# A change to a kernel

A Trainium2 kernel in raw Bass. Each change is traced through the code before it is run; then its result is given, and at the end why.

## The inputs

The reference program's inputs, by name, type and shape:

~~~text
L0_attn_x: float32 [4, 1024, 128]
L0_attn_W_qkv_v: float32 [32, 128]
L0_attn_W_qkv_u: float32 [384, 32]
L0_attn_W_o_v: float32 [32, 128]
L0_attn_W_o_u: float32 [128, 32]
L0_ffn_gate_w1: float32 [128, 128]
L0_ffn_gate_b1: float32 [128]
L0_ffn_gate_w2: float32 [8, 128]
L0_ffn_gate_b2: float32 [8]
L0_ffn_W1: float32 [512, 128]
L0_ffn_b1: float32 [512]
L0_ffn_W2: float32 [128, 512]
L0_ffn_b2: float32 [128]
L0_ffn_TW1: float32 [8, 512, 128]
L0_ffn_Tb1: float32 [8, 512]
L0_ffn_TW2: float32 [8, 128, 512]
L0_ffn_Tb2: float32 [8, 128]
L1_attn_Wq: float32 [128, 128]
L1_attn_Wk: float32 [128, 128]
L1_attn_Wv: float32 [128, 128]
L1_ffn_Wqkv: float32 [6, 128, 3072]
L1_ffn_q_scale: float32 [6, 64]
L1_ffn_k_scale: float32 [6, 64]
L1_ffn_Wo: float32 [6, 1024, 128]
L1_ffn_ln_g: float32 [6, 128]
L1_ffn_ln_b: float32 [6, 128]
L1_ffn_W1: float32 [6, 128, 682]
L1_ffn_b1: float32 [6, 682]
L1_ffn_W2: float32 [6, 341, 128]
L1_ffn_b2: float32 [6, 128]
~~~

## The kernel

This version passes the check below. Parts that the changes do not touch are left out, as marked.

~~~python
from contextlib import ExitStack
import concourse.bass as bass
import numpy as np
from concourse import mybir
F32 = mybir.dt.float32
BF16 = mybir.dt.bfloat16
ALU = mybir.AluOpType
ACT = mybir.ActivationFunctionType
AX_X = mybir.AxisListType.X
P = 128
BATCH, SEQ, DIM = 4, 1024, 128
TOKENS = BATCH * SEQ
TILES = TOKENS // P
TPB = SEQ // P
CH = 512
CHUNKS = TOKENS // CH
HEADS = 16
HD = DIM // HEADS
RANK = 32
FF, EXPERTS = 512, 8
DEPTH, DH, WIN = 6, 64, 32
INNER = HEADS * DH
# ... lines 23 to 29 left out
GH = 4
GROUPS = BATCH * HEADS // GH
SM_SCALE = 1.0 / float(np.sqrt(np.float32(HD)))
FIRST = 1
def ds(start, n):
    return bass.ds(start, n)
# ... lines 36 to 65 left out
def build(nc, A, out_dram):
    with ExitStack() as whole:
        def keep(name, shape, dt=F32):
            return whole.enter_context(nc.sbuf_tensor(name, shape, dt))
        XT = keep("XT", [P, TOKENS])
# ... lines 71 to 88 left out
        with ExitStack() as ctx:
            vals = ctx.enter_context(nc.sbuf_tensor("a1_vals", [P, TILES, HEADS, HD + 1], F32))
            attn = ctx.enter_context(nc.sbuf_tensor("a1_attn", [P, TILES, DIM], F32))
            project(nc, A, "a1", XT, X0, vals, q_parts, k_parts, low_rank=True)
            attention(nc, A, "a1", vals, attn, q_parts, k_parts, ident, causal=False)
            finish(nc, A, "a1", XT, X0, attn, ident, ones, eps, low_rank=True)
        expert_ffn(nc, A, XT, X0, ones, eps)
        with ExitStack() as ctx:
            vals = ctx.enter_context(nc.sbuf_tensor("a2_vals", [P, TILES, HEADS, HD + 1], F32))
            attn = ctx.enter_context(nc.sbuf_tensor("a2_attn", [P, TILES, DIM], F32))
            project(nc, A, "a2", XT, X0, vals, q_parts, k_parts, low_rank=False)
            attention(nc, A, "a2", vals, attn, q_parts, k_parts, ident, causal=True)
            finish(nc, A, "a2", XT, X0, attn, ident, ones, eps, low_rank=False)
        XS = keep("XS", [P, BATCH * (SEQ + 1)])
        windowed(nc, A, XT, ident, ones, eps, XS)
        last_norm(nc, XT, XS, ones, eps, out_dram)
def project(nc, A, tag, XT, X0, vals, q_parts, k_parts, low_rank):
    with ExitStack() as ctx:
        def sb(name, shape, dt=F32):
            return ctx.enter_context(nc.sbuf_tensor(f"{tag}p_{name}", shape, dt))
# ... lines 109 to 114 left out
        rest = sb("rest", [P, 2, 2, CH])
        p_src = ctx.enter_context(nc.psum_tensor(f"{tag}p_psrc", [P, CH], F32))
        p_qk = ctx.enter_context(nc.psum_tensor(f"{tag}p_pqk", [P, 2, CH], F32))
        p_v = ctx.enter_context(nc.psum_tensor(f"{tag}p_pv", [P, 4, DIM], F32))
# ... lines 119 to 122 left out
        with nc.Block() as block:
# ... lines 124 to 142 left out
            def _(pe):
                pe.wait_ge(weights, 32 if low_rank else 48)
                with pe.Fori(0, CHUNKS) as c:
# ... lines 146 to 155 left out
                    for t in range(4):
                        mm = nc.tensor.matmul(p_v[:, t, :], src[:, t * P:(t + 1) * P],
                                              w[:, 2 * DIM:3 * DIM], start=True, stop=True)
                    mm.then_inc(v_ready, 1)
            @block.scalar
            def _(act):
                with act.Fori(0, CHUNKS) as c:
                    if low_rank:
                        act.wait_ge(down, c + 1 + FIRST)
                        act.wait_ge(v_ready, c + FIRST)
                        nc.scalar.copy(src[:, :], p_src[0:RANK, :]).then_inc(src_ready, 1)
                    else:
                        act.wait_ge(v_ready, c + FIRST)
                        nc.scalar.copy(src[:, :], XT[:, ds(c * CH + X0, CH)]).then_inc(src_ready, 1)
                    act.wait_ge(v_ready, c + 1 + FIRST)
                    nc.scalar.copy(vals[:, ds(c * 4, 4), :, 0:HD],
                                   p_v[:, :, :].rearrange("p t (h d) -> p t h d", h=HEADS)).then_inc(v_kept, 1)
            @block.vector
            def _(dve):
                ones_col = vals[:, :, :, HD:HD + 1].rearrange("p t h o -> p (t h) o")
                nc.vector.memset(ones_col, 1.0)
                for c in range(CHUNKS):
                    for s in range(2):
# ... lines 179 to 184 left out
                        nc.vector.tensor_tensor(rest[:, s, 0, :], p_qk[:, s, :], part[:, s, 0, :],
                                                ALU.subtract).then_inc(rest1, 1)
                        dve.wait_ge(rest1, n + 1 + FIRST)
                        nc.vector.tensor_copy(part[:, s, 1, :], rest[:, s, 0, :]).then_inc(second, 1)
                        dve.wait_ge(second, n + 1 + FIRST)
                        nc.vector.tensor_tensor(part[:, s, 2, :], rest[:, s, 0, :], part[:, s, 1, :],
                                                ALU.subtract).then_inc(third, 1)
def attention(nc, A, tag, vals, attn, q_parts, k_parts, ident, causal):
    with ExitStack() as ctx:
        def sb(name, shape, dt=F32):
            return ctx.enter_context(nc.sbuf_tensor(f"{tag}_{name}", shape, dt))
        sem = semaphores(nc, ctx, f"{tag}")
        QS = sb("QS", [P, 2, GH, SEQ], BF16)
        KS = sb("KS", [P, 2, GH, SEQ], BF16)
        KZ = sb("KZ", [P, 2, GH, SEQ], BF16)
        V = [sb(f"V{i}", [P, TPB, GH, 32]) for i in range(2)]
# ... lines 201 to 209 left out
        p_s = ctx.enter_context(nc.psum_tensor(f"{tag}_ps", [P, 2, 2, CH], F32))
        p_m = ctx.enter_context(nc.psum_tensor(f"{tag}_pm", [P, 2, CH], F32))
        p_o = ctx.enter_context(nc.psum_tensor(f"{tag}_po", [P, CH], F32))
        p_t = ctx.enter_context(nc.psum_tensor(f"{tag}_pt", [P, 4, GH, 32], F32))
# ... lines 214 to 231 left out
        with nc.Block() as block:
# ... lines 233 to 249 left out
            def _(pool):
                nc.gpsimd.memset(KS[:, :, :, :], 0.0).then_inc(zeroed, 1)
                nc.gpsimd.memset(V[0][:, :, :, :], 0.0).then_inc(v_ready, 1)
                nc.gpsimd.memset(V[1][:, :, :, :], 0.0).then_inc(v_ready, 1)
                pool.wait_ge(v_ready, 2 + FIRST)
                with pool.Fori(0, GROUPS // 2) as i:
                    for par in range(2):
# ... lines 257 to 260 left out
                        nc.gpsimd.tensor_copy(V[par][:, :, :, 0:HD + 1], src).then_inc(v_ready, 1)
            @block.vector
            def _(dve):
# ... lines 264 to 290 left out
                def keep_out(g, half):
                    u = g * 2 + half
                    dve.wait_ge(weighted, g * NS + ends[half] + 1 + FIRST)
                    dve.wait_ge(o_turned, u + FIRST)
                    nc.vector.tensor_copy(osum[:, :], p_o[:, :]).then_inc(o_kept, 1)
# ... lines 296 to 311 left out
                with dve.Fori(0, GROUPS // 2) as i:
                    for par in range(2):
# ... lines 314 to 316 left out
                        for s in range(NS):
                            if s == ends[0] + 2:
                                keep_out(g, 0)
# ... lines 320 to 326 left out
                        keep_out(g, 1)
                        normalise(g, 1, pos)
            @block.tensor
            def _(pe):
                pe.wait_ge(cast, 1 + FIRST)
                def max_chunk(k, g, par):
# ... lines 333 to 339 left out
                    mm = nc.tensor.matmul(out, QS[:, par, h, qt * P:(qt + 1) * P],
                                          KZ[:, par, h, kc * CH:kc * CH + width], start=True, stop=True)
                    if diag:
                        mm = nc.tensor.matmul(p_m[:, k % 2, width - P:width], cmaskb[:, 0, :],
                                              cmaskb[:, 1, :], start=False, stop=True, skip_group_check=True)
                    mm.then_inc(maxima, 1)
# ... lines 346 to 350 left out
                def score(s, g, par, pair):
                    hq, kt, c0 = steps[s]
                    pe.wait_ge(exped, (g * (2 * NS) + (2 * s + pair - 1 if s else 0)) + FIRST)
                    for e in range(2):
# ... lines 355 to 357 left out
                        mm = nc.tensor.matmul(p_s[:, pair, e, c0:CH], KS[:, par, h, kt * P:(kt + 1) * P],
                                              QS[:, par, h, q0:(hq + 1) * CH], start=True, stop=True)
                        if diag:
                            mm = nc.tensor.matmul(p_s[:, pair, e, c0:c0 + P], cmaskb[:, 0, :],
                                                  cmaskb[:, 2, :], start=False, stop=True,
                                                  skip_group_check=True)
                    mm.then_inc(scores, 1)
                def weigh(s, g, par):
# ... lines 366 to 371 left out
                    for h in range(GH):
                        mm = nc.tensor.matmul(p_o[32 * h:32 * h + 32, c0:CH], V[par][:, kt, h, :],
                                              probs[:, s % 2, h, c0:CH], start=kt == 0, stop=s in ends,
                                              skip_group_check=True)
                    mm.then_inc(weighted, 1)
                def turn_out(u, maxima_before):
# ... lines 378 to 380 left out
                    for t in range(4):
                        mm = nc.tensor.transpose(p_t[:, t, :, :].rearrange("p h d -> p (h d)"),
                                                 osum[:, t * P:(t + 1) * P], ident[:, :])
                    mm.then_inc(o_turned, 1)
# ... lines 385 to 390 left out
                with pe.Fori(0, GROUPS // 2) as i:
# ... lines 392 to 415 left out
            def _(act):
# ... lines 417 to 423 left out
                with act.Fori(0, GROUPS // 2) as i:
# ... lines 425 to 438 left out
def finish(nc, A, tag, XT, X0, attn, ident, ones, eps, low_rank):
    with ExitStack() as ctx:
        def sb(name, shape, dt=F32):
            return ctx.enter_context(nc.sbuf_tensor(f"{tag}f_{name}", shape, dt))
# ... lines 443 to 449 left out
        p_t = ctx.enter_context(nc.psum_tensor(f"{tag}f_pt", [P, CH], F32))
        p_low = ctx.enter_context(nc.psum_tensor(f"{tag}f_plow", [P, CH], F32))
        p_y = ctx.enter_context(nc.psum_tensor(f"{tag}f_py", [P, CH], F32))
# ... lines 453 to 457 left out
        with nc.Block() as block:
# ... lines 459 to 464 left out
            def _(pe):
                if low_rank:
                    pe.wait_ge(weights, 32)
                with pe.Fori(0, CHUNKS) as c:
                    pe.wait_ge(staged, c + 1 + FIRST)
                    pe.wait_ge(ln["resid"], c + FIRST)
                    for t in range(4):
                        mm = nc.tensor.transpose(p_t[:, t * P:(t + 1) * P], stage[:, t * P:(t + 1) * P],
                                                 ident[:, :])
                    mm.then_inc(t_done, 1)
# ... lines 475 to 483 left out
            def _(act):
                with act.Fori(0, CHUNKS) as c:
                    if low_rank:
                        act.wait_ge(t_done, c + 1 + FIRST)
                        nc.scalar.copy(turned[:, :], p_t[:, :]).then_inc(t_kept, 1)
                        act.wait_ge(low_done, c + 1 + FIRST)
                        nc.scalar.copy(low[:, :], p_low[0:RANK, :]).then_inc(low_kept, 1)
                    layer_norm_act(nc, act, stat, sd, eps, ln, c)
            @block.vector
            def _(dve):
                with dve.Fori(0, CHUNKS) as c:
# ... lines 495 to 503 left out
def expert_ffn(nc, A, XT, X0, ones, eps):
    WC = 2 * FF + FF // P + 1
    B1, B2 = 2 * FF, 2 * FF + FF // P
    with ExitStack() as ctx:
        def sb(name, shape, dt=F32):
            return ctx.enter_context(nc.sbuf_tensor(f"ffn_{name}", shape, dt))
# ... lines 510 to 518 left out
        hid = sb("hid", [P, CH])
# ... lines 520 to 528 left out
        p_y = ctx.enter_context(nc.psum_tensor("ffn_py", [P, CH], F32))
# ... lines 530 to 535 left out
        with nc.Block() as block:
# ... lines 537 to 543 left out
            def _(pe):
                pe.wait_ge(weights, 96)
                with pe.Fori(0, BATCH) as b:
# ... lines 547 to 558 left out
                    for half in range(2):
# ... lines 560 to 570 left out
                        for f in range(4):
                            mm = nc.tensor.matmul(p_y[:, :], merged[:, FF + f * P:FF + (f + 1) * P],
                                                  u[:, f, :], start=f == 0, stop=f == 3)
                        mm.then_inc(y_done, 1)
                        layer_norm_pe(nc, pe, stat, ones, resid, sq, ln, b * 2 + half)
            @block.scalar
            def _(act):
                act.wait_ge(weights, 96)
                with act.Fori(0, BATCH) as b:
                    for half in range(2):
# ... lines 581 to 583 left out
                        nc.scalar.activation(hid[:, :], p_h[:, :], ACT.Relu, bias=gb1[:, 0:1],
# ... lines 585 to 593 left out
            def _(dve):
                dve.wait_ge(weights, 96)
                with dve.Fori(0, BATCH) as b:
# ... lines 597 to 621 left out
def windowed(nc, A, XT, ident, ones, eps, XS):
    PAIR = 2 * P
    PPL = TOKENS // PAIR
    PPB = SEQ // PAIR
    PAIRS = DEPTH * PPL
    BCOLS = SEQ + 1
    KCH = [(0, P), (P, 2 * P), (2 * P, DI)]
    QH = 4
    with ExitStack() as ctx:
        def sb(name, shape, dt=F32):
            return ctx.enter_context(nc.sbuf_tensor(f"w_{name}", shape, dt))
# ... lines 633 to 646 left out
        headsum = sb("headsum", [P, 2, WIN])
# ... lines 648 to 656 left out
        kT = sb("kT", [P, 8, WIN + PAIR])
        n2 = sb("n2", [P, 2, PAIR])
        nrm = sb("nrm", [P, 4, HEADS])
        rn0 = sb("rn0", [P, 4, HEADS])
        rnh = sb("rnh", [P, 4, HEADS])
        rn = sb("rn", [P, 4, HEADS])
        hi = sb("hi", [P, 2, HEADS], BF16)
        mid = sb("mid", [P, 2, HEADS], BF16)
        rest = sb("rest", [P, 2, HEADS])
        three = sb("three", [P, 2, 8, HEADS])
        rkb = sb("rkb", [P, PAIR], BF16)
        rqs = sb("rqs", [P, 2, QH, 4])
        mx = sb("mx", [P, 4, 2 * QH])
        nm = sb("nm", [P, 4, 2, QH])
        den = sb("den", [P, 4, 2 * QH])
        rden = sb("rden", [P, 4, 2 * QH])
        probs = sb("probs", [P, 4, 2, QH, 2 * WIN])
        probsT = sb("probsT", [P, 4, 2, QH, 2, WIN])
        V = sb("V", [P, 2, INNER])
        Vp = sb("Vp", [P, 2, INNER])
        oT = sb("oT", [P, HEADS // 2, 2, P])
# ... lines 678 to 682 left out
        gl = sb("gl", [P, 3, PAIR])
        hid = sb("hid", [P, 3, PAIR])
        p_a = ctx.enter_context(nc.psum_tensor("w_pa", [P, 4, CH], F32))
        p_r = [ctx.enter_context(nc.psum_tensor(f"w_pr{j}", [P, 2, PAIR], F32)) for j in range(3)]
        p_c = ctx.enter_context(nc.psum_tensor("w_pc", [P, 2, PAIR], F32))
        UNIT_BANK = (p_r[2], p_r[0], p_r[1], p_r[2], p_r[0], p_r[1], p_r[2], p_r[0])
        N2_BANK = p_r[1]
        T_BANK = p_r[2]
        F_BANK = (p_r[0], p_r[1], p_r[2])
        RK_BANK = (p_r[0], p_r[1], p_r[2], p_r[0])
        V_BANK = (p_r[1], p_r[2], p_r[0], p_r[1])
        ORDER = (0, 2, 1, 3)
        SWAP = [(x + 16) % 32 for x in range(32)]
        FFN = (("g", 0, 0, 0), ("g", 1, 0, 1), ("g", 2, 1, 0), ("a", 2, 1, 1), ("a", 0, 2, 0), ("a", 1, 2, 1))
# ... lines 697 to 703 stand in the diff
        S = {k: sem(k, 0) for k in LOADS}
# ... lines 705 to 712 stand in the diff
            *(f"{k}{g}" for k in ("mx", "nm", "ex", "den", "rden", "pn", "pt") for g in range(4)))})
        S["x2"] = sem("x2", FIRST + PPL)
        def col(m):
            return m % PPL * PAIR + m % PPL // PPB
        with nc.Block() as block:
            @block.sync
            def _(sp):
                sp.dma_start(rot[:, :, :], A["c_rot"]).then_inc(S["consts"], 16)
                sp.dma_start(ksum[:, :, :], A["c_wmask"]).then_inc(S["consts"], 16)
                sp.dma_start(qT[:, 0:4, :], A["c_headcast"]).then_inc(S["consts"], 16)
                sp.dma_start(headsum[:, :, :], A["c_headsum"]).then_inc(S["consts"], 16)
                for dst, name in ((notfirst, "c_notfirst"), (center, "c_center"), (scales, "w_scales")):
                    sp.dma_start(dst[:, :], A[name]).then_inc(S["consts"], 16)
# ... lines 726 to 738 left out
                def carry_v(m):
                    sp.wait_ge(S["valued"], m + FIRST)
                    sp.dma_start(Vp[0:WIN, 0, :], V[P - WIN:P, 1, :]).then_inc(S["vcarry"], 16)
                def shift_v(m):
                    sp.wait_ge(S["vk1"], m + 1 + FIRST)
                    sp.dma_start(Vp[WIN:P, 0, :], V[0:P - WIN, 0, :]).then_inc(S["vshift"], 16)
                    sp.dma_start(Vp[0:WIN, 1, :], V[P - WIN:P, 0, :]).then_inc(S["vshift"], 16)
                    sp.wait_ge(S["vk3"], m + 1 + FIRST)
                    sp.dma_start(Vp[WIN:P, 1, :], V[0:P - WIN, 1, :]).then_inc(S["vshift"], 16)
                load_k(0), load_q(0), load_v(0), load_o(0), load_1(0), load_2(0)
                sp.wait_ge(S["cleared"], 1 + FIRST)
                for l in range(DEPTH):
# ... lines 751 to 763 left out
                    with sp.Fori(0, PPL - 3) as i:
# ... lines 765 to 777 left out
            def _(pool):
                for tile in (V, Vp):
                    nc.gpsimd.memset(tile[:, :, :], 0.0)
                nc.gpsimd.memset(three[:, :, :, :], 0.0)
# ... lines 782 to 815 left out
                def carry_k(m):
                    pool.wait_ge(S["scored"], m + FIRST)
                    nc.gpsimd.tensor_tensor(
                        kT[:, :, 0:WIN], kT[:, :, PAIR:PAIR + WIN],
                        notfirst[:, ds(m % PPB, 1)].unsqueeze(2).broadcast_to([P, 8, WIN]),
                        ALU.mult).then_inc(S["kcarry"], 1)
                def scale_probs(g, m):
                    pool.wait_ge(S[f"rden{g}"], m + 1 + FIRST)
                    p = probs[:, g, :, :, :].rearrange("p t c j -> p (t c) j")
                    nc.gpsimd.tensor_tensor(p, p, rden[:, g, :].unsqueeze(2).broadcast_to([P, 2 * QH, 2 * WIN]),
                                            ALU.mult).then_inc(S[f"pn{g}"], 1)
                def turn(n, attend, finish, late, early, more=True):
                    if late:
# ... lines 829 to 831 left out
                    if attend:
                        for g in ORDER:
                            scale_probs(g, n - 1)
                    if early:
                        table_q(n + 1)
                        copy_x(n + 1)
                        for u in range(4):
                            rotate(u, n + 1)
                        if more:
                            table_k(n + 2)
                table_k(0)
                table_q(0)
                pool.wait_ge(S["xs"], 4 + FIRST)
                copy_x(0)
                for u in range(4):
                    rotate(u, 0)
# ... lines 848 to 854 stand in the diff
                turn(PAIRS, True, True, False, False)
            @block.tensor
            def _(pe):
                def unit(u, m):
                    if u < 4:
                        w = wk
                        if u == 0:
                            pe.wait_ge(S["x2"], m + 1 + FIRST)
                            pe.wait_ge(S["wk"], m // PPL * 16 + 16)
                        pe.wait_ge(*((S[f"vk{u + 1}"], m + FIRST) if u < 3 else (S["sq0"], m + 1 + FIRST)))
                    else:
                        w = wq
                        if u == 4:
                            pe.wait_ge(S["wq"], m // PPL * 16 + 16)
                        pe.wait_ge(S[f"sq{u - 3}"], m + 1 + FIRST)
                    for j in range(2):
                        f = (u % 4 * 2 + j) * P
                        mm = nc.tensor.matmul(UNIT_BANK[u][:, j, :], w[:, f:f + P], XS[:, ds(col(m), PAIR)],
                                              start=True, stop=True)
                    mm.then_inc(S[f"unit{u}"], 1)
                def norms(m):
                    pe.wait_ge(S["sq7"], m + 1 + FIRST)
                    for a in (1, 0):
                        for j in range(2):
                            for c in range(QH):
                                u = 4 * (1 - a) + 2 * j + c // 2
                                mm = nc.tensor.matmul(N2_BANK[32 * c:32 * c + 32, a, :], headsum[:, j, :],
                                                      sq[:, u, c % 2, :], start=j == 0, stop=j == 1,
                                                      skip_group_check=True)
                    mm.then_inc(S["n2"], 1)
                def turn_norms(m):
                    pe.wait_ge(S["n2c"], m + 1 + FIRST)
                    pe.wait_ge(S["sq6"], m + 1 + FIRST)
                    for a in range(2):
                        for t in range(2):
                            mm = nc.tensor.transpose(T_BANK[:, a, t * P:(t + 1) * P], n2[:, a, t * P:(t + 1) * P],
                                                     ident[:, :])
                    mm.then_inc(S["nturned"], 1)
                def turn_back(m, after_ffn):
                    pe.wait_ge(S["three"], m + 1 + FIRST)
                    if after_ffn:
                        pe.wait_ge(S["rsv"], m - 1 + FIRST)
                    pe.wait_ge(S["rkb"], m + FIRST)
                    for t in range(2):
                        mm = nc.tensor.transpose(p_c[:, 0, t * P:(t + 1) * P],
                                                 three[:, t, :, :].rearrange("p a h -> p (a h)"), ident[:, :])
                    mm.then_inc(S["kturned"], 1)
                def spread_norms(m, after_ffn):
                    pe.wait_ge(S["rkb"], m + 1 + FIRST)
                    for k in range(4):
                        if k == 3:
                            pe.wait_ge(S["kt0"], m + 1 + FIRST)
                        elif after_ffn:
                            pe.wait_ge(S[("gl01", "hid2", "hid")[k]], m - 1 + FIRST)
                        else:
                            pe.wait_ge(S[("sq7", "n2c", "nrm")[k]], m + 1 + FIRST)
                        for j in range(2):
                            mm = nc.tensor.matmul(RK_BANK[k][:, j, :], headcast[:, 2 * k + j, :],
                                                  rkb[:, :], start=True, stop=True)
                        mm.then_inc(S[f"rk{k}"], 1)
                def project_v(m):
                    pe.wait_ge(S["xg"], m + 1 + FIRST)
                    pe.wait_ge(S["wv"], m // PPL * 16 + 16)
                    for k in range(4):
                        if k < 3:
                            pe.wait_ge(S[f"kt{k + 1}"], m + 1 + FIRST)
                        else:
                            pe.wait_ge(S["vk0"], m + 1 + FIRST)
                        t, f = k // 2, k % 2 * CH
                        nc.tensor.matmul(V_BANK[k][:, :, :].rearrange("p a b -> p (a b)"), xg[:, t * P:(t + 1) * P],
                                         wv[:, f:f + CH], start=True, stop=True).then_inc(S[f"v{k}"], 1)
                def scores(m):
# ... lines 927 to 933 stand in the diff
                                         start=True, stop=False, skip_group_check=True)
                    for c in range(QH):
                        for gl in range(2):
                            b = 4 * gl + c
                            for t in range(2):
                                for w in range(4):
                                    q0 = t * P + w * WIN
                                    for e in range(2):
                                        r = slice(64 * e, 64 * e + 64)
                                        mm = nc.tensor.matmul(
# ... lines 944 to 971 stand in the diff
                    for p in range(HEADS // 2):
                        mm = nc.tensor.matmul(p_c[:, 0, :], wo[:, p, :], oT[:, p, :, :].rearrange("p t q -> p (t q)"),
                                              start=p == 0, stop=p == HEADS // 2 - 1)
                    mm.then_inc(S["y"], 1)
                def centre(m):
                    pe.wait_ge(S["x1"], m + 1 + FIRST)
                    nc.tensor.matmul(p_c[:, 1, :], center[:, :], x1[:, 0:PAIR], start=True,
                                     stop=True).then_inc(S["cx"], 1)
                def variance(m):
                    pe.wait_ge(S["xsq"], m + 1 + FIRST)
                    nc.tensor.matmul(p_c[:, 0, :], ones[:, :], xsq[:, :], start=True, stop=True).then_inc(S["var"], 1)
                def ffn_in(m, late, attend):
                    pe.wait_ge(S["w1"], m // PPL * 16 + 16)
                    pe.wait_ge(S["xn"], m + 1 + FIRST)
                    for what, k, bank, at in FFN:
                        if at == 0:
                            if late:
                                pe.wait_ge(S[("sq7", "n2c", "nrm")[bank]], m + 3 + FIRST)
                            elif attend:
                                pe.wait_ge(S[("vk2", "vk3", "vk1")[bank]], PAIRS + FIRST)
                            else:
                                pe.wait_ge(S[("gl01", "hid2", "hid")[bank]], m + FIRST)
                        lo, hi = KCH[k]
                        off = DI if what == "g" else 0
                        mm = nc.tensor.matmul(F_BANK[bank][0:hi - lo, at, :], w1[:, off + lo:off + hi],
                                              xc[:, :], start=True, stop=True)
                        if at == 1:
                            mm.then_inc(S[f"f{bank}"], 1)
                def ffn_out(m, late):
                    pe.wait_ge(S["w2"], m // PPL * 16 + 16)
                    pe.wait_ge(S["hid"], m + 1 + FIRST)
                    if late:
                        pe.wait_ge(S["rkb"], m + 3 + FIRST)
                    for k, (lo, hi) in enumerate(KCH):
                        mm = nc.tensor.matmul(p_c[:, 1, :], w2[0:hi - lo, k, :], hid[0:hi - lo, k, :],
                                              start=k == 0, stop=k == 2)
                    mm.then_inc(S["out"], 1)
                def turn(n, attend, finish, late, early):
                    if attend:
                        scores(n - 1)
                    if late:
                        for u in (4, 5, 6):
                            unit(u, n)
                    if finish:
                        mix(n - 2, attend)
                    if late:
                        unit(7, n)
                    if finish:
                        centre(n - 2)
                    if late:
                        norms(n)
                    if finish:
                        variance(n - 2)
                    if late:
                        turn_norms(n)
# ... lines 1027 to 1039 stand in the diff
                    if early:
                        for u in range(4):
                            unit(u, n + 1)
                pe.wait_ge(S["cleared"], 1 + FIRST)
                pe.wait_ge(S["cast"], 1 + FIRST)
                pe.wait_ge(S["cast2"], 1 + FIRST)
                pe.wait_ge(S["xs"], 4 + FIRST)
                for u in range(4):
# ... lines 1048 to 1054 stand in the diff
                turn(PAIRS, True, True, False, False)
                turn(PAIRS + 1, False, True, False, False)
            @block.scalar
            def _(act):
                nc.scalar.preload_act_table_set("natural_log_exp_and_others")
                def square(u, m):
                    act.wait_ge(S[f"read{u}"], m + 1 + FIRST)
                    if u == 0:
                        act.wait_ge(S["n2"], m + FIRST)
                    nc.scalar.square(sq[:, u, :, :], UNIT_BANK[u][:, :, :]).then_inc(S[f"sq{u}"], 1)
                def exps(g, t, m):
                    act.wait_ge(S[f"nm{g}"], m + 1 + FIRST)
                    if t == 0:
                        act.wait_ge(S[f"pt{g}"], m + FIRST)
                    for c in range(QH):
# ... lines 1070 to 1074 left out
                def keep_norms(m):
                    act.wait_ge(S["n2"], m + 1 + FIRST)
                    act.wait_ge(S["nturned"], m + FIRST)
                    nc.scalar.copy(n2[:, :, :], N2_BANK[:, :, :]).then_inc(S["n2c"], 1)
                def norm_root(m):
                    act.wait_ge(S["nrm"], m + 1 + FIRST)
                    act.wait_ge(S["rn"], m + FIRST)
                    nc.scalar.activation(rn0[:, :, :], nrm[:, :, :], ACT.Ln).then_inc(S["lnn"], 1)
                    act.wait_ge(S["lnn"], m + 1 + FIRST)
                    nc.scalar.activation(rn0[:, :, :], rn0[:, :, :], ACT.Exp, scale=-0.5).then_inc(S["rn0"], 1)
# ... lines 1085 to 1087 left out
                def var_root(m):
                    act.wait_ge(S["var"], m + 1 + FIRST)
                    act.wait_ge(S["xn1"], m + FIRST)
                    nc.scalar.activation(rs0[:, :], p_c[:, 0, :], ACT.Ln, bias=eps[:, 0:1]).then_inc(S["lnv"], 1)
                    act.wait_ge(S["lnv"], m + 1 + FIRST)
                    nc.scalar.activation(rs0[:, :], rs0[:, :], ACT.Exp, scale=-0.5).then_inc(S["rs0"], 1)
                def gelu(m):
                    nc.scalar.preload_act_table(ACT.Gelu)
                    act.wait_ge(S["vecs"], m // PPL * 16 + 16)
                    act.wait_ge(S["hid"], m + FIRST)
                    for k in range(3):
                        act.wait_ge(S["f1" if k == 2 else "f0"], m + 1 + FIRST)
                        n = KCH[k][1] - KCH[k][0]
                        op = nc.scalar.activation(gl[0:n, k, :], F_BANK[k // 2][0:n, k % 2, :], ACT.Gelu,
# ... lines 1102 to 1117 stand in the diff
                        if k == 0:
                            act.wait_ge(S["valued"], m + FIRST)
                        if k == 2:
                            act.wait_ge(S["vcarry"], m * 16 + 16)
                        nc.scalar.copy(V[:, k // 2, k % 2 * CH:(k % 2 + 1) * CH],
                                       V_BANK[k][:, :, :].rearrange("p a b -> p (a b)")).then_inc(S[f"vk{k}"], 1)
                def turn(n, attend, finish, late, early):
                    if attend:
                        exps(0, 0, n - 1)
                        exps(0, 1, n - 1)
                    if late:
                        square(4, n)
                    if attend:
                        exps(2, 0, n - 1)
                    if late:
                        square(5, n)
                    if attend:
                        exps(2, 1, n - 1)
                    if late:
                        square(6, n)
                        square(7, n)
                    if attend:
                        exps(1, 0, n - 1)
                    if finish:
                        square_x(n - 2)
                    if late:
                        keep_norms(n)
                    if finish:
                        var_root(n - 2)
                    if attend:
                        exps(1, 1, n - 1)
                    if late:
                        norm_root(n)
                    if attend:
                        exps(3, 0, n - 1)
                        exps(3, 1, n - 1)
# ... lines 1154 to 1161 stand in the diff
                        for u in range(4):
                            square(u, n + 1)
                    if finish:
                        nc.scalar.preload_act_table_set("natural_log_exp_and_others")
                act.wait_ge(S["cleared"], 1 + FIRST)
                for u in range(4):
# ... lines 1168 to 1174 stand in the diff
                turn(PAIRS, True, True, False, False)
                turn(PAIRS + 1, False, True, False, False)
            @block.vector
            def _(dve):
                nc.vector.memset(XS[64:128, :].rearrange("p (b s) -> p b s", s=BCOLS)[:, :, 0:1], 0.0)
                nc.vector.memset(XS[0:64, :].rearrange("p (b s) -> p b s", s=BCOLS)[:, :, SEQ:BCOLS], 0.0)
                for b in range(BATCH):
                    nc.vector.tensor_copy(XS[0:64, b * BCOLS:b * BCOLS + SEQ], XT[0:64, b * SEQ:(b + 1) * SEQ])
                    nc.vector.tensor_copy(XS[64:128, b * BCOLS + 1:(b + 1) * BCOLS],
                                          XT[64:128, b * SEQ:(b + 1) * SEQ]).then_inc(S["xs"], 1)
                nc.vector.tensor_copy(identb[:, :], ident[:, :]).then_inc(S["cast"], 1)
                dve.wait_ge(S["consts"], 7 * 16)
                nc.vector.tensor_copy(headcast[:, :, :].rearrange("p a f -> p (a f)"),
                                      qT[:, 0:4, :].rearrange("p a f -> p (a f)"))
# ... lines 1189 to 1202 left out
                def maximum(g, m):
                    if g == 0:
                        dve.wait_ge(S["scored"], m + 1 + FIRST)
                    if g == 0:
                        dve.wait_ge(S["rqs"], m + 1 + FIRST)
# ... lines 1208 to 1220 left out
                def turn_probs(g, m):
                    dve.wait_ge(S[f"pn{g}"], m + 1 + FIRST)
                    dve.wait_ge(S["valued"], m + FIRST)
                    nc.vector.transpose(probsT[:, g, :, :, :, :].rearrange("p t c k q -> p (t c k q)"),
                                        probs[:, g, :, :, :].rearrange("p t c j -> p (t c j)")).then_inc(S[f"pt{g}"], 1)
# ... lines 1226 to 1256 left out
                def norm_floor(m):
                    dve.wait_ge(S["nturned"], m + 1 + FIRST)
                    dve.wait_ge(S["rn0"], m + FIRST)
                    src = T_BANK[:, :, :].rearrange("p a (t c r) -> p (a t) c r", t=2, c=QH)[:, :, :, 0:4]
                    nc.vector.tensor_scalar(nrm[:, :, :].rearrange("p a (c r) -> p a c r", c=QH), src, 1e-24, None,
                                            ALU.max).then_inc(S["nrm"], 1)
                def norm_newton(m):
                    dve.wait_ge(S["rn0"], m + 1 + FIRST)
                    nc.vector.tensor_tensor(rnh[:, :, :], nrm[:, :, :], rn0[:, :, :], ALU.mult).then_inc(S["rna"], 1)
                    dve.wait_ge(S["rna"], m + 1 + FIRST)
                    nc.vector.scalar_tensor_tensor(rnh[:, :, :], rnh[:, :, :], -0.5, rn0[:, :, :], ALU.mult,
                                                   ALU.mult).then_inc(S["rnh"], 1)
                    dve.wait_ge(S["rnh"], m + 1 + FIRST)
                    nc.vector.scalar_tensor_tensor(rn[:, :, :], rnh[:, :, :], 1.5, rn0[:, :, :], ALU.add,
                                                   ALU.mult).then_inc(S["rn"], 1)
                def split_norms(m):
                    dve.wait_ge(S["rn"], m + 1 + FIRST)
                    nc.vector.tensor_copy(hi[:, :, :], rn[:, 2:4, :]).then_inc(S["hi"], 1)
                    dve.wait_ge(S["hi"], m + 1 + FIRST)
                    nc.vector.tensor_tensor(rest[:, :, :], rn[:, 2:4, :], hi[:, :, :], ALU.subtract).then_inc(S["rest"], 1)
                    dve.wait_ge(S["rest"], m + 1 + FIRST)
                    nc.vector.tensor_copy(mid[:, :, :], rest[:, :, :]).then_inc(S["mid"], 1)
                    dve.wait_ge(S["kturned"], m + FIRST)
                    nc.vector.tensor_copy(three[:, :, 0, :], hi[:, :, :])
                    dve.wait_ge(S["mid"], m + 1 + FIRST)
                    nc.vector.tensor_copy(three[:, :, 1, :], mid[:, :, :])
                    nc.vector.tensor_tensor(three[:, :, 2, :], rest[:, :, :], mid[:, :, :],
                                            ALU.subtract).then_inc(S["three"], 1)
                def keep_parts(m):
                    dve.wait_ge(S["kturned"], m + 1 + FIRST)
                    dve.wait_ge(S["rk3"], m + FIRST)
                    nc.vector.tensor_copy(rkb[:, :], p_c[:, 0, :]).then_inc(S["rkb"], 1)
                def scale_k(m):
                    for k in range(4):
# ... lines 1291 to 1294 left out
                        b = slice(2 * k, 2 * k + 2)
                        nc.vector.tensor_tensor(kT[:, b, WIN:WIN + PAIR], ksum[:, b, :], RK_BANK[k][:, :, :],
                                                ALU.mult).then_inc(S[f"kt{k}"], 1)
                def keep_scale(m):
                    dve.wait_ge(S["ex3"], m + FIRST)
                    nc.vector.tensor_copy(rqs[:, :, :, :].rearrange("p t c r -> p t (c r)"),
                                          rn[:, 0:2, :]).then_inc(S["rqs"], 1)
                def gate(m):
                    dve.wait_ge(S["out"], m + FIRST)
                    for k in (2, 0, 1):
                        dve.wait_ge(S["f2" if k < 2 else "f1"], m + 1 + FIRST)
                        dve.wait_ge(S["gl"], m + 1 + FIRST)
                        n = KCH[k][1] - KCH[k][0]
                        bank, at = (1, 1) if k == 2 else (2, k)
                        op = nc.vector.scalar_tensor_tensor(hid[0:n, k, :], F_BANK[bank][0:n, at, :],
                                                            vecs[0:n, 4 + k:5 + k], gl[0:n, k, :], ALU.add, ALU.mult)
                        if k:
                            op.then_inc(S["hid2" if k == 2 else "hid"], 1)
# ... lines 1313 to 1319 left out
                def turn(n, attend, finish, late, early):
                    if attend:
                        for g in ORDER:
                            maximum(g, n - 1)
                    if late:
                        for u in (4, 5, 6):
                            products(u, n)
                    if finish:
                        residual(n - 2)
                    if late:
                        products(7, n)
                    if finish:
                        keep_centred(n - 2)
                    if attend:
                        denominator(0, n - 1)
                        denominator(2, n - 1)
                    if late:
                        norm_floor(n)
                    if finish:
                        layer_norm(n - 2)
                    if attend:
                        turn_probs(0, n - 1)
                        turn_probs(2, n - 1)
                    if late:
                        norm_newton(n)
                        split_norms(n)
                    if attend:
                        denominator(1, n - 1)
                        denominator(3, n - 1)
                    if late:
                        keep_scale(n)
                        keep_parts(n)
                    if attend:
                        turn_probs(1, n - 1)
                        turn_probs(3, n - 1)
                    if finish:
                        gate(n - 2)
                    if late:
                        scale_k(n)
                    if finish:
                        second_residual(n - 2)
                    if early:
                        for u in range(4):
                            products(u, n + 1)
                for u in range(4):
# ... lines 1365 to 1371 stand in the diff
                turn(PAIRS, True, True, False, False)
                turn(PAIRS + 1, False, True, False, False)
def last_norm(nc, XT, XS, ones, eps, out_dram):
    with ExitStack() as ctx:
        def sb(name, shape, dt=F32):
            return ctx.enter_context(nc.sbuf_tensor(f"last_{name}", shape, dt))
        sem = semaphores(nc, ctx, "last")
        resid, sq, sd = sb("resid", [P, CH]), sb("sq", [P, CH]), sb("sd", [P, CH])
        stat = ctx.enter_context(nc.psum_tensor("last_stat", [P, 2, CH], F32))
        ln = {k: sem(f"ln_{k}") for k in ("resid", "mean", "sq", "var", "sd", "inv", "cent", "out")}
        stored = sem("stored", 0)
        with nc.Block() as block:
            @block.sync
# ... lines 1385 to 1391 left out
            def _(pe):
                with pe.Fori(0, CHUNKS) as c:
                    layer_norm_pe(nc, pe, stat, ones, resid, sq, ln, c)
            @block.scalar
            def _(act):
                with act.Fori(0, CHUNKS) as c:
                    layer_norm_act(nc, act, stat, sd, eps, ln, c)
            @block.vector
            def _(dve):
                with dve.Fori(0, CHUNKS) as c:
# ... lines 1402 to 1408 left out
def shape_constants():
# ... lines 1410 to 1413 left out
    r = np.arange(P) % WIN
    c = np.arange(WIN)
    before = np.where(c[None, :] < r[:, None], f32(-1e30), f32(0))
    own = np.where(c[None, :] > r[:, None], f32(-1e30), f32(0))
    pairs = SEQ // (2 * P)
    wmask = np.zeros((P, pairs, 2, 4, 2, WIN), f32)
    wmask[:, :, :, :, 0] = before[:, None, None, None]
    wmask[:, :, :, :, 1] = own[:, None, None, None]
    wmask[0:WIN, 0, 0, :, 0] = f32(-1e30)
# ... lines 1423 to 1426 left out
    headsum = np.zeros((P, 2, WIN), f32)
# ... lines 1428 to 1435 left out
    half = np.arange(0, DH, 2, dtype=f32)
    inv_freq = (f32(1.0) / f32(10000.0) ** (half / f32(DH))).astype(f32)
    t = np.arange(SEQ, dtype=f32)
    freqs = (t[:, None] * inv_freq[None, :]).astype(f32)
    base = ((half + f32(0.4 * DH)) / f32(1.4 * DH)).astype(f32)
    power = ((t - SEQ // 2) / f32(WIN // 2)).astype(f32)
# ... lines 1442 to 1445 left out
    place = np.arange(P) % DH
# ... lines 1447 to 1451 left out
def layout(i):
# ... lines 1453 to 1467 left out
    place = np.arange(P) % DH
    dim = place % 32 // 16 * 32 + place // 32 * 16 + place % 16
    partner = (dim + 32) % DH
    scales = np.stack([qs[:, dim], qs[:, partner], ks[:, dim], ks[:, partner]], 1)
    scales = scales.transpose(2, 0, 1).reshape(P, DEPTH * 4)
    def blocks(a):
        return a.reshape(DEPTH, DIM, HEADS, DH)[:, :, :, dim[:DH]].reshape(DEPTH, DIM, INNER)
# ... lines 1475 to 1496 left out
def kernel(**inputs):
# ... lines 1498 to 1502 left out
    A = {k[3:]: nc.dram_tensor(k, v.shape, mybir.dt.from_np(v.dtype), kind="ExternalInput").ap()
# ... lines 1504 to 1508 left out
~~~

## The check

Each version is built for the chip and then run in the instruction-level simulator with its race detector on. The run must end, and the outputs must be finite and agree with the reference within bounds. A version can fail by a data race, a semaphore race, a deadlock, NaN or inf, wrong values, a read of memory that it has not written, or a refusal by the build. The simulator fills memory that was never written with NaN and refuses most reads of bytes that still belong to an earlier tile.

## Change 1, to the kernel above

~~~diff
--- before.py
+++ after.py
@@ -697,7 +697,7 @@
         def s_of(g):
             return p_a[:, g, :].rearrange("p (t c j) -> p t c j", t=2, c=QH)
         def o_of(w):
-            return p_a[:, w, :].rearrange("p (c t e q) -> p c t e q", c=QH, t=2, e=2)
+            return p_a[:, w, :].rearrange("p (b t q) -> p b t q", b=HEADS // 2, t=2)
         def scale_of(g):
             return rqs[:, :, :, g % 2 * 2 + g // 2]
         LOADS = ("consts", "wk", "wq", "wv", "wo", "w1", "w2", "vecs", "vcarry", "vshift")
@@ -705,8 +705,8 @@
         S.update({k: sem(k) for k in (
             "cleared", "cast", "cast2", "xs", "tabq", "tabk", "xg", "kcarry", "scored", "valued", "y", "x1p", "x1",
             "cx", "xc", "xsq", "var", "lnv", "rs0", "rsv", "rsh", "xr", "xn1", "xn", "f0", "f1", "f2", "gl01",
-            "gl", "hid2", "hid", "out", "rqs", "ok0", "ok1", "n2", "n2c", "nturned", "nrm", "lnn", "rn0", "rna", "rnh",
-            "rn", "hi", "rest", "mid", "three", "kturned", "rkb", "valued0",
+            "gl", "hid2", "hid", "out", "rqs", "ok", "n2", "n2c", "nturned", "nrm", "lnn", "rn0", "rna", "rnh",
+            "rn", "hi", "rest", "mid", "three", "kturned", "rkb",
             *(f"{k}{j}" for k in ("rk", "kt") for j in range(4)),
             *(f"unit{u}" for u in range(8)), *(f"read{u}" for u in range(8)), *(f"sin{u}" for u in range(8)), *(f"sq{u}" for u in range(8)),
             *(f"add{u}" for u in range(8)), *(f"v{k}" for k in range(4)), *(f"vk{k}" for k in range(4)),
@@ -848,7 +848,7 @@
                 table_k(1)
                 turn(0, False, False, True, True)
                 turn(1, True, False, True, True)
-                with pool.Fori(0, PAIRS - 4) as i:
+                with nc.Fori(0, PAIRS - 4, engines=bass.OrderedEngineSet([pool.engine]), hint_back_edge=True) as i:
                     turn(i + 2, True, True, True, True)
                 turn(PAIRS - 2, True, True, True, True, more=False)
                 turn(PAIRS - 1, True, True, True, False)
@@ -927,7 +927,7 @@
                     pe.wait_ge(S["add7"], m + 1 + FIRST)
                     pe.wait_ge(S["kcarry"], m + 1 + FIRST)
                     pe.wait_ge(S["kt3"], m + 1 + FIRST)
-                    pe.wait_ge(S["ok1"], m + FIRST)
+                    pe.wait_ge(S["ok"], m + FIRST)
                     for g in range(4):
                         nc.tensor.matmul(p_a[:, g, :], identb[:, :],
                                          maskb[:, ds(m % PPB, 1), :].rearrange("p a f -> p (a f)"),
@@ -944,28 +944,29 @@
                                             s_of(2 * e + gl)[32 * w:32 * w + 32, t, c, :], qT[r, b, q0:q0 + WIN],
                                             kT[r, b, q0:q0 + 2 * WIN], start=False, stop=True, skip_group_check=True)
                     mm.then_inc(S["scored"], 1)
-                def values(gl, m):
-                    if gl == 0:
-                        pe.wait_ge(S["vshift"], m * 48 + 48)
-                        pe.wait_ge(S["ex3"], m + 1 + FIRST)
-                    else:
-                        pe.wait_ge(S["ok0"], m + 1 + FIRST)
-                    pe.wait_ge(S[f"pt{gl}"], m + 1 + FIRST)
-                    pe.wait_ge(S[f"pt{2 + gl}"], m + 1 + FIRST)
-                    both = probsT[:, :, :, :, :, :].rearrange("p (e l) t c k q -> p e l t c k q", e=2)
-                    for c in range(QH):
-                        f = (4 * gl + c) * P
-                        for t in range(2):
-                            for blk in range(2):
-                                for w in range(4):
-                                    r = slice(32 * w, 32 * w + 32)
-                                    mm = nc.tensor.matmul(o_of(w)[:, c, t, :, :], (V if blk else Vp)[r, t, f:f + P],
-                                                          both[r, :, gl, t, c, blk, :], start=blk == 0,
-                                                          stop=blk == 1, skip_group_check=True)
-                    mm.then_inc(S[("valued0", "valued")[gl]], 1)
+                def values(m):
+                    pe.wait_ge(S["vshift"], m * 48 + 48)
+                    pe.wait_ge(S["ex3"], m + 1 + FIRST)
+                    for gl in range(2):
+                        pe.wait_ge(S[f"pt{gl}"], m + 1 + FIRST)
+                        pe.wait_ge(S[f"pt{2 + gl}"], m + 1 + FIRST)
+                        for c in range(QH):
+                            b = 4 * gl + c
+                            for t in range(2):
+                                for blk in range(2):
+                                    for e in range(2):
+                                        f = (2 * b + e) * DH
+                                        for w in range(4):
+                                            r = slice(32 * w, 32 * w + 32)
+                                            mm = nc.tensor.matmul(
+                                                o_of(w)[64 * e:64 * e + 64, b, t, :],
+                                                (V if blk else Vp)[r, t, f:f + DH],
+                                                probsT[r, 2 * e + gl, t, c, blk, :], start=blk == 0, stop=blk == 1,
+                                                skip_group_check=True)
+                    mm.then_inc(S["valued"], 1)
                 def mix(m, has_next):
                     pe.wait_ge(S["wo"], m // PPL * 16 + 16)
-                    pe.wait_ge(S["ok1"], m + 1 + FIRST)
+                    pe.wait_ge(S["ok"], m + 1 + FIRST)
                     pe.wait_ge(S["x2"], m + PPL + FIRST)
                     if has_next:
                         pe.wait_ge(S["rkb"], m + 2 + FIRST)
@@ -1027,13 +1028,10 @@
                     if finish:
                         ffn_in(n - 2, late, attend)
                     if attend:
-                        values(0, n - 1)
+                        values(n - 1)
                     if late:
                         turn_back(n, finish)
                         spread_norms(n, finish)
-                    if attend:
-                        values(1, n - 1)
-                    if late:
                         project_v(n)
                     if finish:
                         ffn_out(n - 2, late)
@@ -1048,7 +1046,7 @@
                     unit(u, 0)
                 turn(0, False, False, True, True)
                 turn(1, True, False, True, True)
-                with pe.Fori(0, PAIRS - 4) as i:
+                with nc.Fori(0, PAIRS - 4, engines=bass.OrderedEngineSet([pe.engine]), hint_back_edge=True) as i:
                     turn(i + 2, True, True, True, True)
                 turn(PAIRS - 2, True, True, True, True)
                 turn(PAIRS - 1, True, True, True, False)
@@ -1102,16 +1100,12 @@
                                                   bias=vecs[0:n, 7 + k:8 + k])
                         if k:
                             op.then_inc(S[("gl01", "gl")[k - 1]], 1)
-                def keep_out(gl, m):
-                    act.wait_ge(S[("valued0", "valued")[gl]], m + 1 + FIRST)
-                    if gl == 0:
-                        act.wait_ge(S["y"], m + FIRST)
+                def keep_out(m):
+                    act.wait_ge(S["valued"], m + 1 + FIRST)
+                    act.wait_ge(S["y"], m + FIRST)
                     for w in range(4):
-                        for e in range(2):
-                            r = slice(64 * e, 64 * e + 64)
-                            op = nc.scalar.copy(oT[r, 4 * gl:4 * gl + 4, :, w * WIN:(w + 1) * WIN],
-                                                o_of(w)[r, :, :, e, :])
-                    op.then_inc(S[f"ok{gl}"], 1)
+                        op = nc.scalar.copy(oT[:, :, :, w * WIN:(w + 1) * WIN], o_of(w))
+                    op.then_inc(S["ok"], 1)
                 def keep_v(m):
                     for k in range(4):
                         act.wait_ge(S[f"v{k}"], m + 1 + FIRST)
@@ -1154,8 +1148,7 @@
                     if finish:
                         gelu(n - 2)
                     if attend:
-                        keep_out(0, n - 1)
-                        keep_out(1, n - 1)
+                        keep_out(n - 1)
                     if late:
                         keep_v(n)
                     if early:
@@ -1168,7 +1161,7 @@
                     square(u, 0)
                 turn(0, False, False, True, True)
                 turn(1, True, False, True, True)
-                with act.Fori(0, PAIRS - 4) as i:
+                with nc.Fori(0, PAIRS - 4, engines=bass.OrderedEngineSet([act.engine]), hint_back_edge=True) as i:
                     turn(i + 2, True, True, True, True)
                 turn(PAIRS - 2, True, True, True, True)
                 turn(PAIRS - 1, True, True, True, False)
@@ -1365,7 +1358,7 @@
                     products(u, 0)
                 turn(0, False, False, True, True)
                 turn(1, True, False, True, True)
-                with dve.Fori(0, PAIRS - 4) as i:
+                with nc.Fori(0, PAIRS - 4, engines=bass.OrderedEngineSet([dve.engine]), hint_back_edge=True) as i:
                     turn(i + 2, True, True, True, True)
                 turn(PAIRS - 2, True, True, True, True)
                 turn(PAIRS - 1, True, True, True, False)
~~~

### Trace

**Step 1. The hunks in order.**
- `o_of(w)`: the view of PSUM bank `p_a[:, w, :]` changes from (c, t, e, q) to (b, t, q), with b of 8, t of 2, q of 32.
- Semaphore names: `ok0`, `ok1` and `valued0` go; `ok` comes.
- Pool, PE, ACT and DVE loops: `X.Fori(0, PAIRS - 4)` becomes `nc.Fori(..., engines=..., hint_back_edge=True)`.
- `scores`: the wait on `ok1` becomes `ok`.
- `values`: two calls per pair become one. Each matmul is 64 columns wide per head e, writing `o_of(w)[64 * e:64 * e + 64, b, t, :]`.
- `mix`: waits on `ok`.
- PE `turn`: `values(n - 1)` stands wholly before `turn_back(n)` and `spread_norms(n)`. Before, the gl=1 half stood after them.
- ACT `keep_out`: four copies over all partitions into `oT`, one `ok` increment, one call in `turn`.

**Step 2. View and sizes.** One bank row is 512 fp32, and 8*2*32 = 512, so the rearrangement fits. `o_of(w)[64e:64e+64, b, t, :]` is [64, 32]. The stationary operand `V[r, t, f:f+64]` is 32 rows by 64 columns, and the moving operand `probsT[r, 2e+gl, t, c, blk, :]` is 32 by 32. The contraction dimension is 32 on both sides, with row tile 32w. Output partitions start at 0 or 64, so the column tile is legal. With b = 4gl+c and f = (2b+e)*64, f reaches 15*64 = 960 and ends at 1024 = INNER. In bounds.

**Step 3. Do two row tiles share a bank?** Row tile w writes only bank w of `p_a`, for w = 0..3. The Trainium skill's PSUM page names different row tiles in one bank as the collision between TensorE writes. Here each row tile has its own bank.

**Step 4. Does a `start` wipe a partial sum?** The order is blk, e, w. For bank 0, b=0, t=0 the sequence is: blk 0 e 0 (start, partitions 0-63), blk 0 e 1 (start, partitions 64-127), blk 1 e 0 (adds), blk 1 e 1 (adds). By the same PSUM page a start clears the bank only on the quadrants written. The e=1 start clears quadrants 2 and 3, leaving the e=0 sum's bits set. The next (b, t) start comes after both blk 1 matmuls. Sums stand.

**Step 5. `keep_out` layout.** `oT` is [P, 8, 2, 128]; the destination `oT[:, :, :, 32w:32w+32]` is [128, 8, 2, 32] and the source has the same shape. Each head's 64 rows land at 64e, and `mix` reads `oT[:, p, :, :]` with p = b. Every element read is written. ScalarE may read PSUM in fp32.

**Step 6. Names.** `ok` is in the updated set; its increment is in `keep_out`, and its waits are in `scores` and `mix`. No printed line uses `ok0`, `ok1` or `valued0` after the change. `valued` still rises once per pair, so `carry_v` (`m + FIRST`), `turn_probs` and `keep_v` keep their counts.

**Step 7. Are the score banks free when `values` writes them?** `values(m)` waits for `ex3` at m+1+FIRST. ACT issues `exps(3, 1)` last among the exps in `turn`, and its queue is FIFO. The increment line inside `exps` is left out. The removed `ok0` wait kept `values(1)` from writing under `keep_out(0)`; now `keep_out` starts only after the single `valued`, at the last matmul, so nothing needs it.

**Step 8. Does moving the gl=1 half ahead of `turn_back` close a cycle?** PE now runs, with attend and late both true:
`values(n - 1)`, then `turn_back(n)`, `spread_norms(n)`, `project_v(n)`.
Inside `values`, for gl=1, stand `pe.wait_ge(S[f"pt{gl}"], m + 1 + FIRST)` and the same for `pt{2 + gl}`. These are `pt1` and `pt3` with m = n-1. They are incremented only in `turn_probs`, `.then_inc(S[f"pt{g}"], 1)`, on DVE.

DVE's `turn`, which the diff leaves alone, runs: `turn_probs(0)`, `turn_probs(2)`, `norm_newton(n)`, `split_norms(n)`, `denominator(1)`, `denominator(3)`, then `keep_scale(n)`, `keep_parts(n)`, and only then `turn_probs(1, n - 1)`, `turn_probs(3, n - 1)`.
`keep_parts(n)` opens with `dve.wait_ge(S["kturned"], m + 1 + FIRST)`. `kturned` rises only in `turn_back(n)` on PE.

**Step 9. The numbers, with FIRST = 1.** The `sem` default is left out, but the waits show a start at FIRST.
- turn(0): attend is false, so `values` is not called. `turn_back(0)` takes `kturned` from 1 to 2. DVE's `keep_parts(0)` needs 2 and passes.
- turn(1): attend and late hold. PE enters `values(0)`: `vshift` needs 48, `ex3` needs 2. For gl=0 `pt0` and `pt2` need 2, and DVE gives both before `keep_parts(1)`. For gl=1 `pt1` needs 2 but still holds 1.
- DVE in turn(1): `split_norms(1)` waits `kturned` at 1+FIRST = 2, met. `keep_parts(1)` waits `kturned` at 3. It holds 2.
- `kturned` reaches 3 only from `turn_back(1)`, which PE issues after `values(0)`.

PE waits for `pt1`, which DVE issues after `keep_parts(1)`; DVE waits for `kturned`, which PE issues after `values(0)`.

**Step 10. Can anything open the ring?** Each engine takes its own instruction stream in order, and a wait holds what follows. The initial value of `kturned` cannot be one larger without letting `keep_parts(0)` pass early, and `turn_back` is the only printed writer. Before the change `values(0, ...)` needed only `pt0` and `pt2`, and `turn_back` preceded the gl=1 half, so the ring was open. The split was what kept it open.

**Step 11. Remaining places.** Pool's `scale_probs` order 0, 2, 1, 3 feeds `pn1` and `pn3` without depending on this ring. The `nc.Fori` loops start at turn(2), after the stall; each still covers one engine with the same count. Whether the builder accepts `OrderedEngineSet` and `hint_back_edge` there is not shown.

**Step 12. Weighing.** The new view, matmul shapes, accumulation order and copies hold. The ring in steps 8 and 9 is met on every schedule at the first turn with both attend and late, turn(1). No printed line shows an earlier race or a refusal. Forecast: PE and DVE should wait on each other for ever, at `pt1` and `kturned`.

Verdict before the run: it deadlocks (chance of passing: 3 in 100).

### Result

The version deadlocked.

~~~text
DeadlockException: Deadlock detected!
simulate(): machine quiescent with 7 timeline(s) still parked — deadlock:
  Core 0: PE waits for DVE, DVE waits for PE.
  The program has branches, so an instruction said to be still to come may never run.
  Core 0: PE is stuck at I-7701 (EventSemaphore, just before kernel.py:961): w_pt1 (Sem240) is 1 and must be >= 2. DVE I-10661 (StreamTranspose, kernel.py:1217) would add 1, but comes 3 instructions after I-10657, where DVE is stuck; 4 more instructions would add to it.
  Core 0: DVE is stuck at I-10657 (EventSemaphore, just before kernel.py:1281): w_kturned (Sem157) is 2 and must be >= 3. PE I-7833 (Matmult, kernel.py:899) would add 1, but comes 131 instructions after I-7701, where PE is stuck; 3 more instructions would add to it.
  Core 0: PL is stuck at I-7070 (TensorCopy, kernel.py:815): w_v3 (Sem210) is 2 and must be >= 3. PE I-7856 (Matmult, kernel.py:924) would add 1, but comes 145 instructions after I-7701, where PE is stuck; 3 more instructions would add to it.
  Core 0: ACT is stuck at I-10028 (EventSemaphore, just before kernel.py:1107): w_valued (Sem119) is 1 and must be >= 2. PE I-7829 (Matmult, kernel.py:961) would add 1, but comes 128 instructions after I-7701, where PE is stuck; 4 more instructions would add to it.
  Core 0: SP is stuck at I-6664 (DMACopy, kernel.py:741): w_valued (Sem119) is 1 and must be >= 2. PE I-7829 (Matmult, kernel.py:961) would add 1, but comes 128 instructions after I-7701, where PE is stuck; 4 more instructions would add to it.
~~~

## Trying a fix

Steps 8 and 9 found it: PE is stuck with `w_pt1` at 1, needing 2, and DVE with `w_kturned` at 2, needing 3. `values(n - 1)` must follow `turn_back(n)` and `spread_norms(n)`, and precede `project_v(n)`, whose `vk0` wait needs `valued` through `keep_out` and `keep_v`.

~~~diff
--- before.py
+++ after.py
@@ -1028,9 +1028,10 @@
                     if finish:
                         ffn_in(n - 2, late, attend)
+                    if late:
+                        turn_back(n, finish)
+                        spread_norms(n, finish)
                     if attend:
                         values(n - 1)
                     if late:
-                        turn_back(n, finish)
-                        spread_norms(n, finish)
                         project_v(n)
                     if finish:
~~~

PE now raises `kturned` before it waits for `pt1` and `pt3`, so `keep_parts` can pass and DVE can reach both transposes. `spread_norms` needs `hid` and `kt0`, which follow those transposes on DVE but need no `valued` of this pair. The merged `values` keeps its own waits, and no count changes. A left-out wait, or a race that the stall hid in the new view or the loops, is the remaining risk; it looks small. Chance of passing: 88 in 100.

The patched version passed the check.

The run confirms that the ring is open; the patched version was not run on a chip. The patch cures the fault and keeps the single `values` call. The cause's "must follow `turn_back(n)` and `spread_norms(n)`" is too strong: `keep_parts(n)` needs this pair's `kturned` but only `rk3` at `m + FIRST`, so directly after `turn_back(n)` should also do (not run). Given up is the gl=0 half's place ahead of both calls.

## Why change 1 failed

The deciding rule is in-order issue on each engine plus a cycle of waits, from the code and the message. Before the change PE issued `turn_back` between the two halves, so of the four `pt` semaphores only `pt0` and `pt2` were needed first. A chip would hang too: the Trainium skill's page on debugging hangs lists an unsatisfiable set of semaphore waits as a cause.

The trace in hindsight. The forecast was right, and steps 8 and 9 decided it.

Step 10 is false where it says `values(0, ...)` "needed only `pt0` and `pt2`": the removed code also waited for `vshift` at `m * 48 + 48` and `ex3` at `m + 1 + FIRST`. The ring is unaffected, since neither depends on the `keep_parts(n)` of the same turn.

Step 9's start value of `kturned` was inferred, because `sem` is left out; the reported 2 agrees with it. Step 11's doubt about `nc.Fori` with `OrderedEngineSet` and `hint_back_edge` is settled: the failing version was built and simulated up to the stall, and the patched version, which keeps those loops, passed the check.

To carry over. When split waits are merged or a block is moved past another on one engine, list each wait it now makes earlier, find the instruction that raises it, and check that neither that instruction nor anything ahead of it on its own engine waits, directly or through other engines, for work now placed after the merged or moved block.
